# A change to a kernel

A Trainium2 kernel in raw Bass. Each change is traced through the code before it is run; then its result is given, and at the end why.

## The inputs

From the reference program:

~~~python
kernel_name = 'mk_vit_tower_d1_tok_img768_r4_a71a41'
~~~

The reference program's inputs, by name, type and shape:

~~~text
x: float32 [32, 3, 96, 96]
L0_tok_W: float32 [192, 768]
L0_tok_b: float32 [192]
L0_attn_ln1_w: float32 [192]
L0_attn_ln1_b: float32 [192]
L0_attn_ln2_w: float32 [192]
L0_attn_ln2_b: float32 [192]
L0_attn_decay: float32 [192]
L0_attn_first: float32 [192]
L0_attn_Wk_a: float32 [192, 192]
L0_attn_Wv_a: float32 [192, 192]
L0_attn_Wr_a: float32 [192, 192]
L0_attn_Wo_a: float32 [192, 192]
L0_attn_Wk_f: float32 [768, 192]
L0_attn_Wv_f: float32 [192, 768]
L0_attn_Wr_f: float32 [192, 192]
L0_ffn_norm1_w: float32 [192]
L0_ffn_norm1_b: float32 [192]
L0_ffn_qkv_w: float32 [576, 192]
L0_ffn_qkv_b: float32 [576]
L0_ffn_proj_w: float32 [192, 192]
L0_ffn_proj_b: float32 [192]
L0_ffn_norm2_w: float32 [192]
L0_ffn_norm2_b: float32 [192]
L0_ffn_w_gate: float32 [192, 8]
L0_ffn_W1: float32 [8, 192, 768]
L0_ffn_b1: float32 [8, 768]
L0_ffn_W2: float32 [8, 768, 192]
L0_ffn_b2: float32 [8, 192]
~~~

## The kernel

This version passes the check below. Parts that the changes do not touch are left out, as marked.

~~~python
from contextlib import ExitStack
import concourse.bass as bass
from concourse import mybir
F32 = mybir.dt.float32
I32 = mybir.dt.int32
U32 = mybir.dt.uint32
ALU = mybir.AluOpType
ACT = mybir.ActivationFunctionType
AX = mybir.AxisListType
B, NT, C = 32, 36, 192
TOK = B * NT
PD = 768
KP = PD // 128
G = 4
GI = B // G
GT = GI * NT
T = 96
GTILES = GT // T
TILES = TOK // T
C1 = C - 128
HID = 768
HB = HID // 128
NH, HD = 12, 16
HS = 3
NS = NH // HS
E = 8
MT = (2 * TOK + E * 127) // 128
# ... lines 28 to 47 left out
VAT = {name: 2 * i for i, name in enumerate(CHAN)}
# ... lines 49 to 59 stand in the diff
        for p in pairs[1:]:
            out.append([("score", p), ("value", p - 1)])
        out.append([("value", pairs[-1])])
        return out
    def back(g):
        return [[("proj", g), ("stats", "g", g)], [("apply", "g", g), ("turn", "g", g), ("logits", g)]]
    def weave(*lists):
        out, n = [], max(len(x) for x in lists)
        at = [0] * len(lists)
        for i in range(n):
            for k, x in enumerate(lists):
                while at[k] < (i + 1) * len(x) / n:
                    out += x[at[k]]
                    at[k] += 1
# ... lines 74 to 83 stand in the diff
    return s
WKV_PARTS = 7
def jobs_of(step):
    kind, x = step[0], step[-1]
    tiles = range(GTILES * x, GTILES * (x + 1))
    if kind == "tok":
        return [("tok", t) for t in tiles]
    if kind == "turn":
        return [("turn", step[1], x, b) for b in range(2)]
    if kind == "kvr":
# ... lines 94 to 101 stand in the diff
        return [("s", x), ("v", x)]
# ... lines 103 to 105 left out
        return [("proj", t) for t in tiles]
    if kind == "logits":
# ... lines 108 to 118 stand in the diff
    STEPS = schedule()
# ... lines 120 to 123 left out
    APPLIED = [s[1:] for s in STEPS if s[0] == "apply"]
    TURNED = [s[1:] for s in STEPS if s[0] == "turn"]
    assert LNS and len(set(JOBS)) == len(JOBS)
    ctx = ExitStack()
    with ctx:
        def sb(name, shape, dt=F32):
            return ctx.enter_context(nc.sbuf_tensor(name, shape, dt))
        def sem(name):
            return ctx.enter_context(nc.semaphore(name))
        ARENA = 2 * E * HID + E * HB * C
# ... lines 134 to 146 left out
        W2 = arena[:, 2 * E * HID:ARENA].rearrange("p (e n) -> p e n", e=E)
        patch = sb("patch", [128, G * KP * GT])
        XP = patch[:, :].rearrange("p (g k t) -> p g k t", g=G, k=KP)
        KE = [patch[:, i * GI * NH * NT:(i + 1) * GI * NH * NT] for i in range(2)]
        ffn = sb("ffn", [128, HB * GT + GTILES * C + 2 * HID])
        KF = ffn[:, 0:HB * GT].rearrange("p (m t) -> p m t", m=HB)
# ... lines 153 to 160 left out
        HTB = KVRW[:, :, :].rearrange("p b n -> p (b n)").rearrange("p (r b t) -> p r b t", r=2, b=2)
# ... lines 162 to 168 left out
        H = sb("h", [T, TILES, C])
        X = sb("x", [T, TILES, C])
        XH = sb("xh", [T, 2 * GTILES, C])
        HT = sb("ht", [128, 2, 2, GT])
        ST = sb("st", [T, TILES, 6])
        MV = sb("mv", [T, TILES, 2])
        VA = sb("va", [T, G, 2, GTILES])
        RS = sb("rs", [T, G, 2, GTILES])
        QT = sb("qt", [128, 2, 2, GT + 32])
        KT = sb("kt", [128, 2, 2, GT])
        HR = sb("hr", [128, 2, 2, 2 * HS * NT])
        VE = sb("ve", [108, 2, 2 * C])
        S = sb("s", [128, 2, NH * NT])
        MX = sb("mx", [128, 2, NH])
        SUM = sb("sum", [128, 2, NH])
        RI = sb("ri", [128, 2, NH])
        PT = sb("pt", [108, 2, 512])
        O = sb("o", [128, 2, C])
        OT = sb("ot", [128, 2, 2, GT])
        LG = sb("lg", [T, TILES, E])
# ... lines 189 to 194 left out
        patch_loaded = [sem(f"patch_loaded{g}") for g in range(G)]
# ... lines 196 to 201 left out
        wu_ready = sem("wu_ready")
# ... lines 203 to 248 stand in the diff
            eng.wait_ge(bank_full[b], n + 1)
# ... lines 250 to 256 stand in the diff
            a, n = CAT[name]
            return CO[0:rows, a:a + n]
# ... lines 259 to 264 stand in the diff
            def then(self, ins):
                self.n += 1
                ins.then_inc(self.s, 1)
            def settle(self):
                self.eng.wait_ge(self.s, self.n)
            def step(self, ins):
                self.then(ins)
                self.settle()
        def bc(ap, shape):
            return ap.to_broadcast(shape)
# ... lines 275 to 282 left out
        def group_tiles(g):
            return range(GTILES * g, GTILES * (g + 1))
# ... lines 285 to 289 left out
        NC2 = 2 * TILES
        ONEB = rcarve(NC2 * 128).rearrange("p (i b) -> p i b", b=128)
        RT = rcarve(NC2 * 2 * MT).rearrange("p (i a) -> p i a", a=2 * MT)
# ... lines 293 to 296 left out
        def qcarve(n, where="q"):
            whole = (QT if where == "q" else KT)[:, :, :, :].rearrange("p a b t -> p (a b t)")
            qat[where] += n
            assert qat[where] <= whole.shape[1]
            return whole[:, qat[where] - n:qat[where]]
# ... lines 302 to 309 left out
        def fcarve(n):
# ... lines 311 to 317 stand in the diff
        IG, IS, EJI = (fcarve(MT).bitcast(I32) for _ in range(3))
        HSB = [fcarve(HID) for _ in range(2)]
        HST = [fcarve(HID) for _ in range(2)]
        xh_dram = nc.dram_tensor("xh_scratch", [TOK, C], F32).ap()
        block = ctx.enter_context(nc.Block())
        @block.sync
        def _(sp):
            def load(name, dst, src):
                sp.dma_start(dst, src).then_inc(loaded[name], 16)
            load("tokw", TOKW, tokw)
            for g in range(G):
                sp.dma_start(XP[:, g], xp[:, g]).then_inc(patch_loaded[g], 16)
# ... lines 330 to 348 left out
            for n, (kind, g) in enumerate(APPLIED):
                if kind == "g":
# ... lines 351 to 357 stand in the diff
            sp.wait_ge(scattered, 16 * MT)
        @block.gpsimd
        def _(pool):
# ... lines 361 to 367 left out
            ch.settle()
# ... lines 369 to 375 stand in the diff
                    n = 2 if step[1] in "ab" else 1
                    pool.wait_ge(var_ready, nstat + 1)
                    src = VA[:, g, 0:n, :].rearrange("p a t -> p (a t)")
                    dst = RS[:, g, 0:n, :].rearrange("p a t -> p (a t)")
# ... lines 380 to 387 stand in the diff
                    pool.wait_ge(xb_ready, nxb + 1)
                    nxb += 1
# ... lines 390 to 415 stand in the diff
                        rows = 128 if b == 0 else C1
                        src = HTB[0:rows, gg % 2, b, 2 * NT * q:2 * NT * (q + 1)].rearrange("p (a t) -> p a t", a=2)
# ... lines 418 to 448 stand in the diff
        def _(act):
            ch = Chain(act, act_step)
# ... lines 451 to 457 stand in the diff
                if kind == "turn":
# ... lines 459 to 461 left out
                    for b in range(2):
                        rows = 128 if b == 0 else C1
                        job = ("turn", step[1], g, b)
                        ps = full(act, job)
# ... lines 466 to 474 stand in the diff
                        act.wait_ge(wu_ready, 1)
                    for w in range(3):
                        for b in range(2):
# ... lines 478 to 487 left out
                            elif w == 1:
                                ins = A(dst(V[c]), src, ACT.Identity)
# ... lines 490 to 498 stand in the diff
                        nexp += 1
                        if what == "p":
                            A(P3, P3, ACT.Exp).then_inc(exp_ready, 1)
                        elif what in ("e2f", "e2b"):
                            x = here(E2F if what == "e2f" else E2B)
                            A(x, x, ACT.Exp).then_inc(exp_ready, 1)
                        else:
# ... lines 506 to 520 stand in the diff
                        ps = full(act, ("rv", t))
                        A(TH[0:T, i, :], ps[0:T, 0:C], ACT.Tanh, scale=0.5).then_inc(th_ready, 1)
                if kind == "qk":
                    for n, dst in (("q", QT), ("k", KT)):
                        if n == "q" and g >= 2:
                            full(act, ("s", (g - 1) * GI // 2 - 1))
                        if n == "k" and g >= 2:
                            act.wait_ge(ke_ready, g - 1)
                        for b in range(2):
                            rows = 128 if b == 0 else C1
                            job = (n, g, b)
# ... lines 532 to 542 stand in the diff
                    job = ("pt", p)
                    ps = full(act, job)
# ... lines 545 to 552 stand in the diff
                    if q == 0 and gg >= 2:
                        full(act, ("proj", GTILES * (gg - 1) - 1))
                    for b in range(2):
                        rows = 128 if b == 0 else C1
# ... lines 557 to 580 stand in the diff
                for i in range(2):
# ... lines 582 to 595 stand in the diff
            TTR, TS, STT, CP, RED = dve.tensor_tensor, dve.tensor_scalar, dve.scalar_tensor_tensor, dve.tensor_copy, dve.tensor_reduce
# ... lines 597 to 603 left out
            dve.sem_inc(wu_ready, 1)
            dve.wait_ge(loaded["tokb"], 16)
            def tok(g):
                for t in group_tiles(g):
# ... lines 608 to 614 stand in the diff
                    ch.then(dve.bn_stats(ST[:, t, :], src[:, t, :]))
# ... lines 616 to 621 left out
                if kind in "ab":
# ... lines 623 to 625 left out
                    dve.sem_inc(var_ready, 1)
                else:
                    ins.then_inc(var_ready, 1)
            def apply(kind, g):
# ... lines 630 to 647 left out
                if kind in "ab":
# ... lines 649 to 651 left out
                    if kind == "b":
                        dve.sem_inc(xb_ready, 1)
# ... lines 654 to 658 left out
            def wkv(c, part):
# ... lines 660 to 662 left out
# ... lines 663 to 669 stand in the diff
# ... lines 670 to 701 left out
                if part == 6:
                    ch.step(STT(p[1], here(er), 1.0, p[0], ALU.add, ALU.mult))
                    ch.step(dve.reciprocal(p[0], p[1]))
                    TTR(dense(Z[c]), t1, p[0], ALU.mult).then_inc(z_ready, 1)
                    dve.wait_ge(z_ready, c + 1)
            def wo(g):
                for t in group_tiles(g):
# ... lines 709 to 716 stand in the diff
                    ps = full(dve, ("rv", t))
# ... lines 718 to 720 left out
# ... lines 721 to 730 stand in the diff
                ch.step(RED(MX[:, p % 2, :], ps, AX.X, ALU.max))
                if p >= 2:
# ... lines 733 to 756 stand in the diff
                for t in group_tiles(g):
# ... lines 758 to 769 stand in the diff
                for t in group_tiles(g):
                    ch.then(dve.max_index(TIX[:, t, :], TOP[:, t, :], LG[:, t, :]))
                ch.settle()
            for step in STEPS:
# ... lines 774 to 780 left out
                elif kind == "wkv":
# ... lines 782 to 789 stand in the diff
                    value(x)
# ... lines 791 to 798 left out
            dve.sem_inc(top_ready, 1)
# ... lines 800 to 826 left out
            ch.step(dve.tensor_tensor_scan(END[:, 0:E], const_("ones", T)[:, 0:E], TE8[:, 0:E], 0.0, ALU.mult, ALU.add))
# ... lines 828 to 834 stand in the diff
# ... lines 835 to 847 left out
            dve.sem_inc(table_ready, 1)
# ... lines 849 to 857 stand in the diff
# ... lines 858 to 860 left out
            dve.sem_inc(gm_ready, 1)
            dve.wait_ge(base_ready, G)
# ... lines 863 to 881 stand in the diff
                for i in range(2):
# ... lines 883 to 898 stand in the diff
            mm = pe.matmul
            def begin(job):
                b, n = PLACE[job]
                if n:
                    pe.wait_ge(bank_free[b], n)
                return banks[:, b, :]
            def end(ins, job):
                ins.then_inc(bank_full[PLACE[job][0]], 1)
# ... lines 907 to 923 left out
            for step in STEPS:
# ... lines 925 to 932 left out
                elif kind == "turn":
                    pe.wait_ge(xh_ready, APPLIED.index(step[1:]) + 1)
                    for b in range(2):
# ... lines 936 to 938 left out
                        for i in range(GTILES):
                            ins = pe.transpose(ps[0:rows, T * i:T * (i + 1)], XH[:, GTILES * (g % 2) + i, 128 * b:128 * b + rows], ident[0:T, 0:T])
# ... lines 941 to 947 stand in the diff
                            lo, n = C * w + 128 * b, 128 if b == 0 else C1
                            base = 0 if b == 0 else C1 * (g % 2)
                            end(over_channels(ps[base:base + n, 0:GT], h_(g, 0, GT), w_(KVRW, lo, lo + n), None), ("kvr", g, w, b))
                elif kind == "wo":
# ... lines 952 to 955 left out
                    for i, t in enumerate(group_tiles(g)):
                        ps = begin(("wo", t))
# ... lines 958 to 969 stand in the diff
                        over_channels(ps[0:T, 0:C], w_(RFW, 0, C), h_(g, T * i, T * (i + 1)), None)
                        if i == 0:
                            pe.wait_ge(kf_ready, HB * (nth + 1))
                        for m in range(HB):
                            ins = mm(ps[0:T, C:2 * C], KF[:, m, T * i:T * (i + 1)], VFW[:, m, :], start=(m == 0), stop=(m == HB - 1))
# ... lines 975 to 981 stand in the diff
                            rows = 128 if b == 0 else C1
                            lo = C * w + 128 * b
                            end(over_channels(ps[0:rows, 0:GT], h_(g, 0, GT, HTB), w_(QKVW, lo, lo + rows), None), (n, g, b))
# ... lines 985 to 991 stand in the diff
# ... lines 992 to 1002 left out
                elif kind == "value":
# ... lines 1004 to 1007 left out
                    for s in range(NS):
# ... lines 1009 to 1028 stand in the diff
                        o1 = OT[0:C1, g % 2, 1, T * i:T * (i + 1)]
# ... lines 1030 to 1036 stand in the diff
                    end(ins, ("lg", g))
# ... lines 1038 to 1040 left out
            end(mm(ps[0:T, T:2 * T], const_("ones", T), M12[:, :], start=True, stop=True), ("rank",))
# ... lines 1042 to 1101 stand in the diff
    n, kind, g = steps.index(step), step[1], step[2]
# ... lines 1103 to 1109 stand in the diff
    import numpy as np
# ... lines 1111 to 1142 left out
        "b2": np.tile(a["L0_ffn_b2"], (TILES, 1)),
# ... lines 1144 to 1153 left out
~~~

## The check

Each version is built for the chip and then run in the instruction-level simulator with its race detector on. The run must end, and the outputs must be finite and agree with the reference within bounds. A version can fail by a data race, a semaphore race, a deadlock, NaN or inf, wrong values, a read of memory that it has not written, or a refusal by the build. The simulator fills memory that was never written with NaN and refuses most reads of bytes that still belong to an earlier tile.

## Change 1, to the kernel above

~~~diff
--- before.py
+++ after.py
@@ -49,11 +49,13 @@
 def schedule():
     def front(g):
         return [("tok", g), ("stats", "a", g), ("apply", "a", g), ("turn", "a", g), ("kvr", g)]
-    def ffn(g):
-        return [[("wo", g), ("stats", "2", g)], [("apply", "2", g), ("turn", "2", g)], [("ff", g)],
-                [("stats", "b", g)]]
+    def ffn(g, h):
+        return [[("wo", g), ("stats", "2", g)], [("wo", h), ("stats", "2", h)],
+                [("apply", "2", g), ("turn", "2", g)], [("kf", g)],
+                [("apply", "2", h), ("turn", "2", h)], [("rv", g)], [("kf", h)], [("stats", "b", g)],
+                [("rv", h)], [("stats", "b", h)]]
     def keys(g):
-        return [[("apply", "b", g)], [("turn", "b", g), ("qk", g)]]
+        return [[("apply", "b", g)], [("turn", "b", g), ("qk", g)], [("spread", g)]]
     def attention(g):
         pairs = range(GI // 2 * g, GI // 2 * (g + 1))
         out = [[("score", pairs[0])]]
@@ -74,10 +76,11 @@
         return out
     def wkv(c):
         return [[("wkv", c, i)] for i in range(WKV_PARTS)]
-    s = front(0) + front(1)
-    s += weave(wkv(0), [[x] for x in front(2) + front(3)])
-    s += weave(wkv(1), ffn(0) + keys(0), ffn(1) + keys(1))
-    s += weave(ffn(2), ffn(3), attention(0) + back(0))
+    (tok0, *ln0, kvr0), (tok1, *ln1, kvr1), (tok2, *ln2, kvr2), (tok3, *ln3, kvr3) = (front(g) for g in range(G))
+    s = [tok0, tok1] + ln0 + [tok2] + ln1 + [kvr0, tok3, kvr1]
+    s += weave(wkv(0), [[x] for x in ln2 + ln3[:-1] + [kvr2, ln3[-1], kvr3]])
+    s += weave(wkv(1), ffn(0, 1) + keys(0) + keys(1))
+    s += weave(ffn(2, 3), attention(0) + back(0))
     s += weave(keys(2), attention(1) + back(1))
     s += weave(keys(3), attention(2) + back(2))
     s += weave(attention(3) + back(3))
@@ -94,8 +97,10 @@
         return [("kvr", x, w, b) for w in range(3) for b in range(2)]
     if kind == "wo":
         return [("wo", t) for t in tiles]
-    if kind == "ff":
-        return [("kf", x, m) for m in range(HB)] + [("rv", t) for t in tiles]
+    if kind == "kf":
+        return [("kf", x, m) for m in range(HB)]
+    if kind == "rv":
+        return [("rv", t) for t in tiles]
     if kind == "qk":
         return [(n, x, b) for n in ("q", "k") for b in range(2)]
     if kind == "score":
@@ -108,11 +113,15 @@
         return [("lg", x)]
     return []
 def moe_jobs():
-    out = [("rank",), ("gturn",)] + [("b2", t) for t in range(TILES)] + [("list",), ("xt", 0), ("h", 0, 0), ("h", 0, 1)]
+    out = [("rank",), ("gturn",), ("list",)] + [("b2", t) for t in range(TILES)]
+    out += [("xt", 0), ("xt", 1), ("h", 0, 0), ("h", 0, 1)]
     for j in range(MT):
+        out += [("ht", j, 0), ("ht", j, 1)]
         if j + 1 < MT:
-            out += [("xt", j + 1), ("h", j + 1, 0), ("h", j + 1, 1)]
-        out += [("ht", j, 0), ("ht", j, 1), ("y", j)]
+            out += [("h", j + 1, 0), ("h", j + 1, 1)]
+        if j + 2 < MT:
+            out.append(("xt", j + 2))
+        out.append(("y", j))
     return out
 def build(nc, xp, chan, const, tokw, tokb, kvrw, wow, kfw, rfw, vfw, qkvw, projw, projb, gatew,
           w1a, w1b, w2, b2, out):
@@ -203,46 +212,29 @@
         var_ready = sem("var_ready")
         rstd_ready = sem("rstd_ready")
         xh_ready = sem("xh_ready")
-        ht_ready = sem("ht_ready")
-        kvr_ready = sem("kvr_ready")
         diff_ready = sem("diff_ready")
         exp_ready = sem("exp_ready")
         z_ready = sem("z_ready")
-        x1_ready = sem("x1_ready")
         hx_ready = sem("hx_ready")
         kf_ready = sem("kf_ready")
         th_ready = sem("th_ready")
         h_ready = sem("h_ready")
         xb_ready = sem("xb_ready")
         xpb_ready = sem("xpb_ready")
-        qk_ready = sem("qk_ready")
         ke_ready = sem("ke_ready")
-        ve_ready = sem("ve_ready")
         hr_ready = sem("hr_ready")
-        sub_ready = sem("sub_ready")
         p_ready = sem("p_ready")
-        ri_ready = sem("ri_ready")
-        pt_ready = sem("pt_ready")
-        o_ready = sem("o_ready")
-        ot_ready = sem("ot_ready")
-        x2_ready = sem("x2_ready")
         base_ready = sem("base_ready")
         xh_stored = sem("xh_stored")
         top_ready = sem("top_ready")
         e2_ready = sem("e2_ready")
         mask_ready = sem("mask_ready")
         gf_ready = sem("gf_ready")
-        gft_ready = sem("gft_ready")
         gm_ready = sem("gm_ready")
         table_ready = sem("table_ready")
         index_ready = sem("index_ready")
-        out_ready = sem("out_ready")
         base_stored = sem("base_stored")
         gathered = sem("gathered")
-        xt_ready = sem("xt_ready")
-        hs_ready = sem("hs_ready")
-        hst_ready = sem("hst_ready")
-        yg_ready = sem("yg_ready")
         scattered = sem("scattered")
         def full(eng, job):
             b, n = PLACE[job]
@@ -250,7 +242,7 @@
             return banks[:, b, :]
         def freed(ins, job):
             ins.then_inc(bank_free[PLACE[job][0]], 1)
-        def after_freed(eng, job):
+        def taken(eng, job):
             b, n = PLACE[job]
             eng.wait_ge(bank_free[b], n + 1)
         def const_(name, rows=128):
@@ -259,6 +251,9 @@
         def chan_(name, b, lo=0, hi=None):
             a = VAT[name] + b
             return CH[lo:(128 if b == 0 else C1) if hi is None else hi, a:a + 1]
+        def turned_(eng, kind, g):
+            for b in range(2):
+                taken(eng, ("turn", kind, g, b))
         class Chain:
             def __init__(self, eng, s):
                 self.eng, self.s, self.n = eng, s, 0
@@ -311,7 +306,8 @@
             fat[0] += n
             assert fat[0] <= ffn.shape[1]
             return ffn[:, fat[0] - n:fat[0]]
-        XG, YG = ([qcarve(C, "k") for _ in range(2)] for _ in range(2))
+        XG = [qcarve(C, "k") for _ in range(3)]
+        YG = [S[:, i, 0:C] for i in range(2)]
         XT = [fcarve(256).rearrange("p (b t) -> p b t", b=2) for _ in range(2)]
         LST = fcarve(2 * MT)
         LT2 = fcarve(2 * MT).rearrange("p (a j) -> p a j", a=2)
@@ -351,7 +347,9 @@
                     sp.wait_ge(xh_ready, n + 1)
                     sp.dma_start(xh_dram[GT * g:GT * (g + 1), :].rearrange("(t p) c -> p t c", p=T),
                                  XH[:, GTILES * (g % 2):GTILES * (g % 2 + 1), :]).then_inc(xh_stored, 16)
-            sp.wait_ge(out_ready, TILES + 1)
+            sp.wait_ge(gm_ready, 1)
+            for t in range(TILES):
+                taken(sp, ("b2", t))
             sp.dma_start(out[0:TOK, :].rearrange("(t p) c -> p t c", p=T), H[:, :, :]).then_inc(base_stored, 16)
             sp.dma_start(out[TOK:TOK + 128, :], O[:, 0, :]).then_inc(base_stored, 16)
             sp.wait_ge(base_stored, 32)
@@ -369,7 +367,7 @@
             pool.sem_inc(cleared, 1)
             pool.wait_ge(loaded["const"], 16)
             pool.wait_ge(loaded["projb"], 16)
-            nstat = nx1 = nxb = nqk = nx2 = 0
+            nstat = nxb = 0
             for step in STEPS:
                 kind, g = step[0], step[-1]
                 if kind == "stats":
@@ -380,8 +378,8 @@
                     pool.tensor_tensor(dst, src, const_("power", T)[:, 0:n * GTILES], ALU.pow).then_inc(rstd_ready, 1)
                     nstat += 1
                 if kind == "stats" and step[1] == "2":
-                    pool.wait_ge(x1_ready, nx1 + 1)
-                    nx1 += 1
+                    for t in group_tiles(g):
+                        taken(pool, ("wo", t))
                     sl = slice(GTILES * g, GTILES * (g + 1))
                     pool.tensor_tensor(H[:, sl, :], H[:, sl, :], X[:, sl, :], ALU.add).then_inc(hx_ready, 1)
                 if kind == "apply" and step[1] == "b":
@@ -390,26 +388,9 @@
                     sl = slice(GTILES * g, GTILES * (g + 1))
                     pool.tensor_tensor(X[:, sl, :], X[:, sl, :], bc(PROJB[:, :].unsqueeze(1), [T, GTILES, C]),
                                        ALU.add).then_inc(xpb_ready, 1)
-                if kind == "qk":
-                    pool.wait_ge(qk_ready, 2 * (nqk + 1))
-                    nqk += 1
-                    if g == 0:
-                        full(pool, ("tok", TILES - 1))
-                    if g >= 2:
-                        full(pool, ("s", (g - 1) * GI // 2 - 1))
-                    for b, heads in ((0, 8), (1, 4)):
-                        rows = 128 if b == 0 else C1
-                        at_ = 0 if b == 0 else GI * 8 * NT
-                        ke = KE[g % 2][0:rows, at_:at_ + GI * heads * NT].rearrange("p (i h t) -> p i h t", i=GI, h=heads)
-                        src = KT[0:rows, g % 2, b, :].rearrange("p (i t) -> p i t", i=GI)
-                        for h in range(heads):
-                            m = const_(f"head{b}", rows)[:, h:h + 1]
-                            ch.then(pool.tensor_scalar(ke[:, :, h, :], src, m, None, ALU.mult))
-                    ch.settle()
-                    pool.sem_inc(ke_ready, 1)
                 if kind == "score":
                     gg, q = divmod(g, GI // 2)
-                    pool.wait_ge(ht_ready, 2 * (TURNED.index(("b", gg)) + 1))
+                    turned_(pool, "b", gg)
                     if g >= 2:
                         full(pool, ("v", g - 2))
                     for b in range(2):
@@ -418,31 +399,30 @@
                         dst = HR[0:rows, g % 2, b, :].rearrange("p (a s t) -> p a s t", a=2, s=HS)
                         pool.tensor_copy(dst, bc(src.unsqueeze(2), [rows, 2, HS, NT])).then_inc(hr_ready, 1)
                 if kind == "stats" and step[1] == "g":
-                    pool.wait_ge(x2_ready, nx2 + 1)
-                    nx2 += 1
+                    for t in group_tiles(g):
+                        taken(pool, ("proj", t))
                     sl = slice(GTILES * g, GTILES * (g + 1))
                     pool.tensor_tensor(H[:, sl, :], H[:, sl, :], X[:, sl, :], ALU.add).then_inc(base_ready, 1)
             pool.wait_ge(index_ready, 1)
             pool.wait_ge(xh_stored, 16 * G)
             def gather(j):
-                if j >= 2:
-                    full(pool, ("xt", j - 2))
-                pool.indirect_dma_start(XG[j % 2], None, xh_dram[:, :],
+                if j >= 3:
+                    full(pool, ("xt", j - 3))
+                pool.indirect_dma_start(XG[j % 3], None, xh_dram[:, :],
                                         bass.IndirectOffsetOnAxis(ap=IG[:, j:j + 1], axis=0)).then_inc(gathered, 16)
-                pool.wait_ge(gathered, 16 * (j + 1))
             def scatter(j):
-                pool.wait_ge(yg_ready, j + 1)
+                taken(pool, ("y", j))
                 if j == 0:
                     pool.wait_ge(base_stored, 32)
                 else:
                     pool.wait_ge(scattered, 16 * j)
                 pool.indirect_dma_start(out[:, :], bass.IndirectOffsetOnAxis(ap=IS[:, j:j + 1], axis=0),
                                         YG[j % 2], None, compute_op=ALU.add).then_inc(scattered, 16)
-            gather(0)
-            gather(1)
+            for j in range(3):
+                gather(j)
             for j in range(MT):
-                if j + 2 < MT:
-                    gather(j + 2)
+                if j + 3 < MT:
+                    gather(j + 3)
                 scatter(j)
             pool.wait_ge(scattered, 16 * MT)
         @block.scalar
@@ -451,7 +431,7 @@
             A = act.activation
             act.wait_ge(loaded["chan"], 16)
             act.wait_ge(cleared, 1)
-            nturn = nexp = 0
+            nexp = 0
             affine = {"a": ("ln1_w", "ln1_b"), "2": ("ln2_w", "ln2_b"), "b": ("n1_w", "n1_b"), "g": ("n2_w", "n2_b")}
             for step in STEPS:
                 kind, g = step[0], step[-1]
@@ -466,9 +446,6 @@
                         ht = HTB if step[1] == "b" else HT
                         ins = A(ht[0:rows, g % 2, b, :], ps[0:rows, 0:GT], ACT.Identity, bias=chan_(b_, b), scale=chan_(w, b))
                         freed(ins, job)
-                        after_freed(act, job)
-                        act.sem_inc(ht_ready, 1)
-                    nturn += 1
                 if kind == "kvr":
                     c, half = divmod(g, 2)
                     if g == 0:
@@ -490,9 +467,6 @@
                             else:
                                 ins = A(dst(ER[c]), src, ACT.Exp, scale=-1.0)
                             freed(ins, job)
-                            after_freed(act, job)
-                    ch.settle()
-                    act.sem_inc(kvr_ready, 1)
                 if kind == "wkv" and step[2] in EXPS:
                     for what in EXPS[step[2]]:
                         act.wait_ge(diff_ready, nexp + 1)
@@ -506,15 +480,17 @@
                             x = here(E1F if what == "e1f" else E1B)
                             ch.step(A(x[:, 0:CI, :], x[:, 0:CI, :], ACT.Exp, bias=WU[:, 0:1]))
                             A(x[:, CI:IC, :], x[:, CI:IC, :], ACT.Exp, bias=WU[:, 1:2]).then_inc(exp_ready, 1)
-                if kind == "ff":
+                if kind == "kf":
                     if ffs(STEPS, g):
                         full(act, ("rv", GTILES * ffs(STEPS, g)[0] + GTILES - 1))
-                    for m in range(HB):
-                        job = ("kf", g, m)
-                        ps = full(act, job)
-                        freed(A(KF[:, m, :], ps[:, 0:GT], ACT.Relu), job)
-                        after_freed(act, job)
-                        A(KF[:, m, :], KF[:, m, :], ACT.Square).then_inc(kf_ready, 1)
+                    for m in range(HB + 1):
+                        if m < HB:
+                            ps = full(act, ("kf", g, m))
+                            freed(A(KF[:, m, :], ps[:, 0:GT], ACT.Relu), ("kf", g, m))
+                        if m:
+                            taken(act, ("kf", g, m - 1))
+                            A(KF[:, m - 1, :], KF[:, m - 1, :], ACT.Square).then_inc(kf_ready, 1)
+                if kind == "rv":
                     if ffs(STEPS, g):
                         act.wait_ge(h_ready, ffs(STEPS, g)[1])
                     for i, t in enumerate(group_tiles(g)):
@@ -532,11 +508,9 @@
                             ps = full(act, job)
                             ins = A(dst[0:rows, g % 2, b, 0:GT], ps[0:rows, 0:GT], ACT.Identity, bias=chan_(n + "_b", b))
                             freed(ins, job)
-                            after_freed(act, job)
-                        act.sem_inc(qk_ready, 1)
                 if kind == "score":
                     p = step[1]
-                    act.wait_ge(sub_ready, p + 1)
+                    taken(act, ("s", p))
                     A(S[:, p % 2, :], S[:, p % 2, :], ACT.Exp, scale=HD ** -0.5).then_inc(p_ready, 1)
                 if kind == "value":
                     p = step[1]
@@ -545,8 +519,6 @@
                     if p >= 2:
                         full(act, ("pv", p - 2))
                     freed(A(PT[:, p % 2, :], ps[0:108, :], ACT.Copy), job)
-                    after_freed(act, job)
-                    act.sem_inc(pt_ready, 1)
                     job = ("ot", p)
                     ps = full(act, job)
                     gg, q = divmod(p, GI // 2)
@@ -557,24 +529,18 @@
                         src = ps[0:rows, 128 * b:128 * b + 128].rearrange("p (a q) -> p a q", a=2)[:, :, 0:NT]
                         dst = OT[0:rows, gg % 2, b, 2 * NT * q:2 * NT * (q + 1)].rearrange("p (a q) -> p a q", a=2)
                         ins = A(dst, src, ACT.Identity, bias=chan_("v_b", b))
-                        if b == 0:
-                            ch.step(ins)
-                        else:
+                        if b == 1:
                             freed(ins, job)
-                    after_freed(act, job)
-                    act.sem_inc(ot_ready, 1)
             act.wait_ge(top_ready, 1)
             A(DD[:, 0:TILES], DD[:, 0:TILES], ACT.Exp).then_inc(e2_ready, 1)
-            act.wait_ge(out_ready, TILES + 1)
+            act.wait_ge(gm_ready, 1)
             def turned(j):
                 job = ("xt", j)
                 ps = full(act, job)
                 if j >= 2:
                     full(act, ("h", j - 2, 1))
-                ch.step(A(XT[j % 2][:, 0, :], ps[:, 0:128], ACT.Identity, bias=chan_("n2_b", 0), scale=chan_("n2_w", 0)))
+                A(XT[j % 2][:, 0, :], ps[:, 0:128], ACT.Identity, bias=chan_("n2_b", 0), scale=chan_("n2_w", 0))
                 freed(A(XT[j % 2][0:C1, 1, :], ps[0:C1, 128:256], ACT.Identity, bias=chan_("n2_b", 1), scale=chan_("n2_w", 1)), job)
-                after_freed(act, job)
-                act.sem_inc(xt_ready, 1)
             def gelu(j):
                 if j >= 2:
                     full(act, ("ht", j - 2, 1))
@@ -582,14 +548,13 @@
                     job = ("h", j, i)
                     ps = full(act, job)
                     freed(A(HSB[j % 2][:, 384 * i:384 * (i + 1)], ps[:, 0:384], ACT.Gelu), job)
-                    after_freed(act, job)
-                    act.sem_inc(hs_ready, 1)
             turned(0)
+            turned(1)
             gelu(0)
-            for j in range(MT):
+            for j in range(1, MT):
+                gelu(j)
                 if j + 1 < MT:
                     turned(j + 1)
-                    gelu(j + 1)
         @block.vector
         def _(dve):
             ch = Chain(dve, dve_step)
@@ -608,7 +573,7 @@
                     ps = full(dve, ("tok", t))
                     freed(TTR(H[:, t, :], ps[0:T, 0:C], TOKB[:, :], ALU.add), ("tok", t))
                 for t in group_tiles(g):
-                    after_freed(dve, ("tok", t))
+                    taken(dve, ("tok", t))
             def stats(kind, g):
                 src = H if kind in "ab" else X
                 for t in group_tiles(g):
@@ -663,7 +628,10 @@
                 t1, t2 = dense(MF[:, 0:WN]), dense(MB[:, 0:WN])
                 rev = slice(None, None, -1)
                 if part == 0:
-                    dve.wait_ge(kvr_ready, 2 * (c + 1))
+                    for g in (2 * c, 2 * c + 1):
+                        for w in range(3):
+                            for b in range(2):
+                                taken(dve, ("kvr", g, w, b))
                     ch.then(dve.tensor_tensor_scan(MF[:, 0:WL], W[:, 0:WL], k[:, 0:WL], FAR, ALU.add, ALU.max))
                     ch.step(dve.tensor_tensor_scan(MB[:, 0:WL][:, rev], W[:, 0:WL][:, rev], k[:, 0:WL][:, rev], FAR, ALU.add, ALU.max))
                 if part == 1:
@@ -709,8 +677,7 @@
                     ps = full(dve, ("wo", t))
                     freed(TTR(X[:, t, :], ps[0:T, 0:C], X[:, t, :], ALU.add), ("wo", t))
                 for t in group_tiles(g):
-                    after_freed(dve, ("wo", t))
-                dve.sem_inc(x1_ready, 1)
+                    taken(dve, ("wo", t))
             nth, nff, nproj = [0], [0], [0]
             def ff(g):
                 for i, t in enumerate(group_tiles(g)):
@@ -721,10 +688,25 @@
                 nff[0] += 1
                 dve.wait_ge(hx_ready, nff[0])
                 for i, t in enumerate(group_tiles(g)):
-                    after_freed(dve, ("rv", t))
+                    taken(dve, ("rv", t))
                     ch.then(STT(H[:, t, :], TH[0:T, i, :], 0.5, H[:, t, :], ALU.mult, ALU.add))
                 ch.settle()
                 dve.sem_inc(h_ready, 1)
+            def spread(g):
+                if g == 0:
+                    full(dve, ("tok", TILES - 1))
+                if g >= 2:
+                    full(dve, ("s", (g - 1) * GI // 2 - 1))
+                for b, heads in ((0, 8), (1, 4)):
+                    taken(dve, ("k", g, b))
+                    rows = 128 if b == 0 else C1
+                    at_ = 0 if b == 0 else GI * 8 * NT
+                    ke = KE[g % 2][0:rows, at_:at_ + GI * heads * NT].rearrange("p (i h t) -> p i h t", i=GI, h=heads)
+                    src = KT[0:rows, g % 2, b, :].rearrange("p (i t) -> p i t", i=GI)
+                    for h in range(heads):
+                        ins = TS(ke[:, :, h, :], src, const_(f"head{b}", rows)[:, h:h + 1], None, ALU.mult)
+                        if (b, h) == (1, 3):
+                            ins.then_inc(ke_ready, 1)
             def score(p):
                 ps = full(dve, ("s", p))[:, 0:NH * NT].rearrange("p (h k) -> p h k", h=NH)
                 e = S[:, p % 2, :].rearrange("p (h k) -> p h k", h=NH)
@@ -733,24 +715,22 @@
                     full(dve, ("pt", p - 2))
                     full(dve, ("pv", p - 2))
                 freed(TTR(e, ps, bc(MX[:, p % 2, :].unsqueeze(2), [128, NH, NT]), ALU.subtract), ("s", p))
-                after_freed(dve, ("s", p))
-                dve.sem_inc(sub_ready, 1)
                 pv = full(dve, ("v", p))[0:108, 0:2 * C].rearrange("p (a c) -> p a c", a=2)
                 freed(TTR(VE[:, p % 2, :].rearrange("p (a c) -> p a c", a=2), pv,
                           bc(const_("slab", 108).unsqueeze(1), [108, 2, C]), ALU.mult), ("v", p))
-                after_freed(dve, ("v", p))
-                dve.sem_inc(ve_ready, 1)
+            def value(p):
+                e = S[:, p % 2, :].rearrange("p (h k) -> p h k", h=NH)
                 dve.wait_ge(p_ready, p + 1)
                 ch.step(RED(SUM[:, p % 2, :], e, AX.X, ALU.add))
                 ch.step(dve.reciprocal(RI[:, p % 2, :], SUM[:, p % 2, :]))
-            def value(p):
-                ps = full(dve, ("pv", p))[:, 0:C].rearrange("p (h d) -> p h d", h=NH)
+                ps = full(dve, ("pv", p))
                 if p >= 2:
                     full(dve, ("ot", p - 2))
-                freed(TTR(O[:, p % 2, :].rearrange("p (h d) -> p h d", h=NH), ps,
-                          bc(RI[:, p % 2, :].unsqueeze(2), [128, NH, HD]), ALU.mult), ("pv", p))
-                after_freed(dve, ("pv", p))
-                dve.sem_inc(o_ready, 1)
+                for a in range(2):
+                    r = slice(64 * a, 64 * a + 64)
+                    ins = TTR(O[r, p % 2, :].rearrange("p (h d) -> p h d", h=NH), ps[r, C * a:C * (a + 1)].rearrange("p (h d) -> p h d", h=NH),
+                              bc(RI[r, p % 2, :].unsqueeze(2), [64, NH, HD]), ALU.mult)
+                freed(ins, ("pv", p))
             def proj(g):
                 nproj[0] += 1
                 dve.wait_ge(xpb_ready, projs(STEPS, g))
@@ -758,12 +738,11 @@
                     ps = full(dve, ("proj", t))
                     freed(TTR(X[:, t, :], ps[0:T, 0:C], X[:, t, :], ALU.add), ("proj", t))
                 for t in group_tiles(g):
-                    after_freed(dve, ("proj", t))
-                dve.sem_inc(x2_ready, 1)
+                    taken(dve, ("proj", t))
             def logits(g):
                 ps = full(dve, ("lg", g))[0:T, 0:GTILES * E].rearrange("p (t e) -> p t e", e=E)
                 freed(CP(LG[:, GTILES * g:GTILES * (g + 1), :], ps), ("lg", g))
-                after_freed(dve, ("lg", g))
+                taken(dve, ("lg", g))
                 for t in group_tiles(g):
                     ch.then(dve.max(TOP[:, t, :], LG[:, t, :]))
                 ch.settle()
@@ -782,8 +761,10 @@
                     wkv(step[1], step[2])
                 elif kind == "wo":
                     wo(x)
-                elif kind == "ff":
+                elif kind == "rv":
                     ff(x)
+                elif kind == "spread":
+                    spread(x)
                 elif kind == "score":
                     score(x)
                 elif kind == "value":
@@ -828,7 +809,7 @@
             ch.step(TTR(BASE[:, 0:E], END[:, 0:E], TE8[:, 0:E], ALU.subtract))
             ch.step(TS(BASE[:, 0:E], BASE[:, 0:E], 128.0, None, ALU.mult))
             freed(TTR(sf, ps[0:T, 0:T].rearrange("p (t e) -> p t e", e=E), et(TOTC[:, :]).rearrange("p e t -> p t e"), ALU.add), ("rank",))
-            after_freed(dve, ("rank",))
+            taken(dve, ("rank",))
             ch.step(TTR(sf, sf, bc(BASE[:, 0:E].unsqueeze(1), [T, TILES, E]), ALU.add))
             for c, m in enumerate((m1, m2)):
                 ch.step(TTR(tmp, m, sf, ALU.mult))
@@ -849,9 +830,19 @@
             ch.step(TTR(EJC[:, :, :], bc(iota[:, 0:MT].unsqueeze(2), [T, MT, E]), bc(END[:, 0:E].unsqueeze(1), [T, MT, E]), ALU.is_ge))
             ch.step(RED(EJ[:, :], EJC[:, :, :], AX.X, ALU.add))
             ch.step(TS(EJI[0:T, :], EJ[:, :], float(E - 1), None, ALU.min))
+            ps = full(dve, ("list",))
+            freed(CP(LST[:, :], ps[:, 0:2 * MT]), ("list",))
+            taken(dve, ("list",))
+            ch.then(TS(LT2[:, 0, :], LST[:, 0:MT], -1.0, 0.0, ALU.add, ALU.max))
+            ch.then(TS(LT2[:, 1, :], LST[:, 0:MT], 0.0, const_("spare"), ALU.is_equal, ALU.mult))
+            ch.settle()
+            ch.then(CP(IG[:, :], LT2[:, 0, :]))
+            ch.then(STT(IS[:, :], LST[:, 0:MT], -1.0, LT2[:, 1, :], ALU.add, ALU.add))
+            ch.settle()
+            dve.sem_inc(index_ready, 1)
             ps = full(dve, ("gturn",))
             freed(CP(GFT[:, :], ps[0:T, 0:T]), ("gturn",))
-            after_freed(dve, ("gturn",))
+            taken(dve, ("gturn",))
             for t in range(TILES):
                 ch.then(TS(GM[:, t, :], GFT[:, :], const_("tile", T)[:, t:t + 1], None, ALU.mult))
             ch.then(dve.memset(O[:, 0, :], 0.0))
@@ -863,19 +854,6 @@
             for t in range(TILES):
                 ps = full(dve, ("b2", t))
                 freed(TTR(H[:, t, :], ps[0:T, 0:C], H[:, t, :], ALU.add), ("b2", t))
-                after_freed(dve, ("b2", t))
-                dve.sem_inc(out_ready, 1)
-            dve.sem_inc(out_ready, 1)
-            ps = full(dve, ("list",))
-            freed(CP(LST[:, :], ps[:, 0:2 * MT]), ("list",))
-            after_freed(dve, ("list",))
-            ch.then(TS(LT2[:, 0, :], LST[:, 0:MT], -1.0, 0.0, ALU.add, ALU.max))
-            ch.then(TS(LT2[:, 1, :], LST[:, 0:MT], 0.0, const_("spare"), ALU.is_equal, ALU.mult))
-            ch.settle()
-            ch.then(CP(IG[:, :], LT2[:, 0, :]))
-            ch.then(STT(IS[:, :], LST[:, 0:MT], -1.0, LT2[:, 1, :], ALU.add, ALU.add))
-            ch.settle()
-            dve.sem_inc(index_ready, 1)
             def hst(j):
                 if j >= 2:
                     full(dve, ("y", j - 2))
@@ -883,16 +861,12 @@
                     job = ("ht", j, i)
                     ps = full(dve, job)
                     freed(CP(HST[j % 2][:, 384 * i:384 * (i + 1)], ps[:, 0:384]), job)
-                    after_freed(dve, job)
-                    dve.sem_inc(hst_ready, 1)
             for j in range(MT):
                 hst(j)
                 if j >= 2:
                     dve.wait_ge(scattered, 16 * (j - 1))
                 ps = full(dve, ("y", j))
                 freed(TS(YG[j % 2], ps[:, 0:C], LST[:, MT + j:MT + j + 1], None, ALU.mult), ("y", j))
-                after_freed(dve, ("y", j))
-                dve.sem_inc(yg_ready, 1)
         @block.tensor
         def _(pe):
             ident = const_("ident")
@@ -941,7 +915,7 @@
                         end(ins, job)
                 elif kind == "kvr":
                     need("kvrw")
-                    pe.wait_ge(ht_ready, 2 * (TURNED.index(("a", g)) + 1))
+                    turned_(pe, "a", g)
                     for w in range(3):
                         for b in range(2):
                             ps = begin(("kvr", g, w, b))
@@ -958,12 +932,13 @@
                         z0 = Z[c][:, GT * half + T * i:GT * half + T * (i + 1)]
                         z1 = Z[c][base:base + C1, CI * NT + T * i:CI * NT + T * (i + 1)]
                         end(over_channels(ps[0:T, 0:C], w_(WOW, 0, C, base), (z0, z1), None), ("wo", t))
-                elif kind == "ff":
+                elif kind == "kf":
                     need("kfw", "rfw", "vfw")
-                    pe.wait_ge(ht_ready, 2 * (TURNED.index(("2", g)) + 1))
+                    turned_(pe, "2", g)
                     for m in range(HB):
                         ps = begin(("kf", g, m))
                         end(over_channels(ps[:, 0:GT], h_(g, 0, GT), w_(KFW, 128 * m, 128 * (m + 1)), None), ("kf", g, m))
+                elif kind == "rv":
                     nth = ffs(STEPS, g)[1] if ffs(STEPS, g) else 0
                     for i, t in enumerate(group_tiles(g)):
                         ps = begin(("rv", t))
@@ -975,7 +950,7 @@
                         end(ins, ("rv", t))
                 elif kind == "qk":
                     need("qkvw")
-                    pe.wait_ge(ht_ready, 2 * (TURNED.index(("b", g)) + 1))
+                    turned_(pe, "b", g)
                     for w, n in enumerate("qk"):
                         for b in range(2):
                             ps = begin((n, g, b))
@@ -985,7 +960,9 @@
                 elif kind == "score":
                     p = g
                     gg, q = divmod(p, GI // 2)
-                    pe.wait_ge(ke_ready, qks(STEPS, gg))
+                    pe.wait_ge(ke_ready, gg + 1)
+                    for b in range(2):
+                        taken(pe, ("q", gg, b))
                     ps = begin(("s", p))
                     for a in range(2):
                         i = 2 * q + a
@@ -1009,20 +986,22 @@
                         ins = pe.transpose(ps[0:108, 128 * s:128 * (s + 1)], S[:, p % 2, 108 * s:108 * (s + 1)], ident)
                     end(ins, ("pt", p))
                     ps = begin(("pv", p))
-                    pe.wait_ge(pt_ready, p + 1)
-                    pe.wait_ge(ve_ready, p + 1)
-                    for a in range(2):
-                        for s in range(NS):
-                            ins = mm(ps[64 * a:64 * a + 64, 48 * s:48 * (s + 1)], PT[:, p % 2, 128 * s + 64 * a:128 * s + 64 * a + 64],
-                                     VE[:, p % 2, C * a + 48 * s:C * a + 48 * (s + 1)], start=True, stop=True)
+                    taken(pe, ("pt", p))
+                    taken(pe, ("v", p))
+                    ve = VE[:, p % 2, :].rearrange("p (a c) -> p a c", a=2)
+                    po = ps[:, 0:2 * C].rearrange("p (a c) -> p a c", a=2)
+                    for s in range(NS):
+                        ins = mm(po[:, :, 48 * s:48 * (s + 1)], PT[:, p % 2, 128 * s:128 * (s + 1)],
+                                 ve[:, :, 48 * s:48 * (s + 1)], start=True, stop=True)
                     end(ins, ("pv", p))
-                    pe.wait_ge(o_ready, p + 1)
+                    taken(pe, ("pv", p))
                     ps = begin(("ot", p))
                     pe.transpose(ps[:, 0:128], O[:, p % 2, 0:128], ident)
                     end(pe.transpose(ps[0:C1, 128:256], O[:, p % 2, 128:C], ident), ("ot", p))
                 elif kind == "proj":
                     need("projw")
-                    pe.wait_ge(ot_ready, GI // 2 * (g + 1))
+                    for p in range(GI // 2 * g, GI // 2 * (g + 1)):
+                        taken(pe, ("ot", p))
                     for i, t in enumerate(group_tiles(g)):
                         ps = begin(("proj", t))
                         o0 = OT[:, g % 2, 0, T * i:T * (i + 1)]
@@ -1030,7 +1009,7 @@
                         end(over_channels(ps[0:T, 0:C], w_(PROJW, 0, C), (o0, o1), None), ("proj", t))
                 elif kind == "logits":
                     need("gatew")
-                    pe.wait_ge(ht_ready, 2 * (TURNED.index(("g", g)) + 1))
+                    turned_(pe, "g", g)
                     ps = begin(("lg", g))
                     for i in range(GTILES):
                         ins = over_channels(ps[0:T, E * i:E * (i + 1)], w_(GATEW, 0, E), h_(g, T * i, T * (i + 1)), None)
@@ -1042,60 +1021,62 @@
             pe.wait_ge(gf_ready, 1)
             ps = begin(("gturn",))
             end(pe.transpose(ps[0:T, 0:T], GF[:, :], ident[0:T, 0:T]), ("gturn",))
+            pe.wait_ge(table_ready, 1)
+            ps = begin(("list",))
+            for i in range(NC2):
+                ins = mm(ps[:, 0:2 * MT], ONEB[:, i, :], RT[:, i, :], start=(i == 0), stop=(i == NC2 - 1))
+            end(ins, ("list",))
             pe.wait_ge(gm_ready, 1)
             need("b2")
             for t in range(TILES):
                 ps = begin(("b2", t))
                 end(mm(ps[0:T, 0:C], GM[:, t, :], B2[:, :], start=True, stop=True), ("b2", t))
-            pe.wait_ge(table_ready, 1)
-            ps = begin(("list",))
-            for i in range(NC2):
-                ins = mm(ps[:, 0:2 * MT], ONEB[:, i, :], RT[:, i, :], start=(i == 0), stop=(i == NC2 - 1))
-            end(ins, ("list",))
             need("w1a", "w1b", "w2")
-            def up(j, e):
+            def turn_tokens(j):
                 pe.wait_ge(gathered, 16 * (j + 1))
                 ps = begin(("xt", j))
-                pe.transpose(ps[:, 0:128], XG[j % 2][:, 0:128], ident)
-                end(pe.transpose(ps[0:C1, 128:256], XG[j % 2][:, 128:C], ident), ("xt", j))
-                pe.wait_ge(xt_ready, j + 1)
+                pe.transpose(ps[:, 0:128], XG[j % 3][:, 0:128], ident)
+                end(pe.transpose(ps[0:C1, 128:256], XG[j % 3][:, 128:C], ident), ("xt", j))
+            def up(j):
+                e = expert[j] = pe.value_load(EJI[0:1, j:j + 1], min_val=0, max_val=E - 1)
+                taken(pe, ("xt", j))
                 for i in range(2):
                     ps = begin(("h", j, i))
                     mm(ps[:, 0:384], XT[j % 2][:, 0, :], W1A[:, bass.ds(e, 1), 384 * i:384 * (i + 1)], start=True, stop=False)
                     end(mm(ps[:, 0:384], XT[j % 2][0:C1 + 1, 1, :], W1B[0:C1 + 1, bass.ds(e, 1), 384 * i:384 * (i + 1)],
                            start=False, stop=True), ("h", j, i))
-            def down(j, e):
+            def turn_hidden(j):
                 for i in range(2):
-                    pe.wait_ge(hs_ready, 2 * j + i + 1)
+                    taken(pe, ("h", j, i))
                     ps = begin(("ht", j, i))
                     for k in range(3):
                         at_ = 384 * i + 128 * k
                         ins = pe.transpose(ps[:, 128 * k:128 * (k + 1)], HSB[j % 2][:, at_:at_ + 128], ident)
                     end(ins, ("ht", j, i))
+            def down(j):
                 ps = begin(("y", j))
                 for k in range(HB):
                     if k % 3 == 0:
-                        pe.wait_ge(hst_ready, 2 * j + k // 3 + 1)
-                    ins = mm(ps[:, 0:C], HST[j % 2][:, 128 * k:128 * (k + 1)], W2[:, bass.ds(e, 1), C * k:C * (k + 1)],
+                        taken(pe, ("ht", j, k // 3))
+                    ins = mm(ps[:, 0:C], HST[j % 2][:, 128 * k:128 * (k + 1)], W2[:, bass.ds(expert[j], 1), C * k:C * (k + 1)],
                              start=(k == 0), stop=(k == HB - 1))
                 end(ins, ("y", j))
-            def expert(j):
-                return pe.value_load(EJI[0:1, j:j + 1], min_val=0, max_val=E - 1)
-            e_next = expert(0)
-            up(0, e_next)
+            expert = {}
+            turn_tokens(0)
+            turn_tokens(1)
+            up(0)
             for j in range(MT):
-                e_now = e_next
+                turn_hidden(j)
                 if j + 1 < MT:
-                    e_next = expert(j + 1)
-                    up(j + 1, e_next)
-                down(j, e_now)
+                    up(j + 1)
+                if j + 2 < MT:
+                    turn_tokens(j + 2)
+                down(j)
 EXPS = {1: ("e1f", "e2f", "e1b", "e2b"), 2: ("p",)}
 def ffs(steps, g):
-    order = [s[-1] for s in steps if s[0] == "ff"]
+    order = [s[-1] for s in steps if s[0] == "rv"]
     n = order.index(g)
     return (order[n - 1], n) if n else None
-def qks(steps, g):
-    return [s[-1] for s in steps if s[0] == "qk"].index(g) + 1
 def projs(steps, g):
     return [s[-1] for s in steps if s[0] == "apply" and s[1] == "b"].index(g) + 1
 def ht_readers(steps, step):
@@ -1103,7 +1084,7 @@
     if kind == "b":
         return [("v", (g - 1) * GI // 2 - 1)] if g >= 2 else [("kvr", G - 1, 2, 1)]
     for s in reversed(steps[:n]):
-        if s[0] in ("kvr", "ff", "logits") and s[-1] % 2 == g % 2:
+        if s[0] in ("kvr", "rv", "logits") and s[-1] % 2 == g % 2:
             return [jobs_of(s)[-1]]
     return []
 def kernel(**inputs):
~~~

### Trace

1. The diff, in order.
- `schedule`: "ff" splits into "kf" and "rv", two groups interleave, keys gains "spread", and the front order changes.
- `jobs_of` and `moe_jobs`: new PSUM job order (list before b2, xt two ahead).
- Semaphores: ht_ready, kvr_ready, x1/x2_ready, qk_ready, sub/ve/ri/pt/o/ot_ready, gft_ready, out_ready, xt/hs/hst/yg_ready are removed. `taken` waits on `bank_free` from any engine.
- XG goes from 2 to 3 slots in KT, and YG moves into S.
- sp waits gm_ready and every b2 `taken`.
- Pool: key spreading moves to DVE. `gather` loses `pool.wait_ge(gathered, 16 * (j + 1))` and runs three deep.
- ACT: no self waits, a Relu/Square pipeline, OT and XT halves without a step.
- DVE: `spread`, the sum moved to `value`, a split O write, list before gturn.
- PE: pv becomes three 128-row matmuls, and the MoE order changes.

2. Job order against PE order. `moe_jobs` gives rank, gturn, list, b2 0..11, xt0, xt1, h0, then per j: ht j, h j+1, xt j+2, y j. PE issues rank, gturn, list, b2, `turn_tokens(0)`, `turn_tokens(1)`, `up(0)`, then turn_hidden, up(j+1), turn_tokens(j+2), down. At j=0 that is ht0, h1, xt2, y0. With MT = (2304+1016)//128 = 25, j=23 gives ht23, h24, y23, and j=24 gives ht24, y24. Both lists agree.

3. Could `taken` be met by the wrong increment? Job n of bank b adds to `bank_free[b]` once, and PE's `begin` for the bank's next job waits for it first. So value n+1 comes only from job n, and later increments only raise it. The cross-engine use is ordered.

4. ACT in the MoE part: turned0, turned1, gelu0, gelu1, turned2, gelu2, ..., turned24, gelu24. PE makes h1 before xt2, so the orders agree. XT[j%2] reuse waits `full(act, ("h", j - 2, 1))`, and HSB reuse waits ht j-2. No cycle appears here.

5. kf/rv: the order is kf0, turn(2,1), rv0, kf1, rv1. KF has one copy, and ACT's kf1 waits for the last rv of group 0. PE's rv waits `HB * (nth + 1)`: 6, then 12. In the ACT loop m=0 does Relu only, m=1 does Relu 1 then Square 0 after `taken`, and m=6 does Square 5. That makes six increments. `ht_readers` looks for "rv", the last HT reader; kf of the same group comes earlier on PE.

6. `hx_ready`: pool does stats "2" for 0, 1, 2, 3, and ff runs 0, 1, 2, 3, so `nff` matches. Pool's H += X follows `taken` on each wo tile.

7. `spread`: DVE takes ("k", g, b) before reading KT. KE[0] for g=2 waits for s 3, and g=3 waits for s 7. KT rewrite at g=2 waits for ke_ready 1. The increment sits at (1,3), the last of 8+4 operations. Does it cover the eleven before? The Trainium skill's TensorE clock-gate page states ACT and DVE queues are strict FIFO, and the increment is on an engine instruction. The same argument serves the OT halves, the XT halves and the two O halves. No same-engine consumer reads those outputs unsettled. It rests on FIFO completion in the detector, a smaller risk.

8. pv: lhsT is PT[108, 128], rhs is [108, 2, 48], and the output is [128, 2, 48] in one bank with 2C = 384 fp32 = 1536 B. Each matmul has start=True and its own columns, so cleared bits harm nothing. DVE reads rows 0:64 at columns 0:192 and rows 64:128 at 192:384. These are the wanted diagonal pieces, and all of O is written. VE comes through `taken` v and PT through `taken` pt.

9. S and p_ready: `score(p)` no longer waits for exp, but `value(p)` waits `p_ready` p+1 before RED. score(p+2) comes after value(p), so S[p%2] is not overwritten early.

10. Tail tables: PE's list waits table_ready, and DVE reads list and then gturn, both already issued by PE. index_ready follows the IG and IS settle. YG is 192 of 432 columns of S; reuse waits `scattered` 16(j-1). The ones row of XT is written in lines left out.

11. Gather buffers: XG[j%3] is reused only after `full(pool, ("xt", j - 3))`. Slot data is protected against an early overwrite. The question is the landing side.

12. Can PE's gather wait be met by another gather? Before, gather(j) ended with `pool.wait_ge(gathered, 16 * (j + 1))`, so only one was in flight. Now `for j in range(3): gather(j)` issues gathers 0, 1, 2 with nothing between; gather(0..2) has no `full` wait. All three carry `.then_inc(gathered, 16)` on one semaphore. PE's first wait is `pe.wait_ge(gathered, 16 * (j + 1))` = 16.

13. The 16 is sixteen separate +1s from engines finishing independently. The Trainium skill's DMA page says that two DMAs in flight on one semaphore let a wait for 16(k+1) pass before DMA k has landed, since DMA k+1's early completions fill the count, and that DMAs on one queue are not ordered. Example: 10 from gather 0 and 6 from gather 1 reach 16, while PE transposes XG[0]. Likewise 32 may be met with gather 2's share.

14. Does another line close it? In turn_tokens(0) the wait on gathered is the only link to XG[0]. Pool's next waits are `full` of xt 0 in gather(3), which itself follows that PE read, and `taken` y 0. Neither orders gather 1 behind gather 0. At a middle trip, gather(5) waits xt 2, which implies only the ambiguous count 48, waited for while gather 3 may be open. Nothing closes it.

15. Other shared DMA semaphores: base_stored is waited only at the full 32, xh_stored only at 16*G, and each scatter j≥1 waits 16*j before issue. Those remain unambiguous, unlike gathered.

16. Ranking: the gathered fault exists on every build of this program, since three gathers are always issued unordered against partial-count waits. The resulting unordered read of XG would be a data race, but the ambiguous wait is its root and is met first. The FIFO reliance in step 7 ranks lower. The forecast is a semaphore race on `gathered`.

Verdict before the run: it fails with a semaphore race (chance of passing: 10 in 100).

### Result

The version failed with a semaphore race.

~~~text
SemaphoreRace: PE (I-3779) waits for semaphore $167 gathered >= 16, which can be met by Pool (I-270) (incremented it to 16) and also by Pool (I-276) (incremented it to 48): on hardware the wait may pass after either.
~~~

## Trying a fix

Steps 12 to 14 found it. PE (I-3779) is the `gathered >= 16` wait; Pool (I-270), reaching 16, and Pool (I-276), reaching 48, fit gathers 0 and 2. Each XG slot needs its own semaphore, because restoring Pool's wait would undo the gathers in flight.

~~~diff
--- before.py
+++ after.py
@@ -235,5 +235,5 @@
         index_ready = sem("index_ready")
         base_stored = sem("base_stored")
-        gathered = sem("gathered")
+        gathered = [sem(f"gathered{i}") for i in range(3)]
         scattered = sem("scattered")
         def full(eng, job):
@@ -410,5 +410,5 @@
                     full(pool, ("xt", j - 3))
                 pool.indirect_dma_start(XG[j % 3], None, xh_dram[:, :],
-                                        bass.IndirectOffsetOnAxis(ap=IG[:, j:j + 1], axis=0)).then_inc(gathered, 16)
+                                        bass.IndirectOffsetOnAxis(ap=IG[:, j:j + 1], axis=0)).then_inc(gathered[j % 3], 16)
             def scatter(j):
                 taken(pool, ("y", j))
@@ -1034,5 +1034,5 @@
             need("w1a", "w1b", "w2")
             def turn_tokens(j):
-                pe.wait_ge(gathered, 16 * (j + 1))
+                pe.wait_ge(gathered[j % 3], 16 * (j // 3 + 1))
                 ps = begin(("xt", j))
                 pe.transpose(ps[:, 0:128], XG[j % 3][:, 0:128], ident)
~~~

Gather j is number `j // 3` on its slot's semaphore, and gather j+3 follows `full(pool, ("xt", j))`, hence PE's wait for j. Each wait therefore counts only finished earlier gathers and its own. Two semaphores are added where many were removed. What remains is a fault in the expert loop that the first one hid, such as the reliance on completion order in step 7; scatters stay one at a time. A pass is likely. Chance of passing: 88 in 100.

The patched version passed the check.

The pass confirms the cause and the forecast. Giving each slot its own semaphore cures the fault: a wait can no longer be met by another slot's gather. No order is added, and three gathers still go out without a Pool wait, so the price is two more semaphores. No printed line shows another place to mend. The patched version was not run on a chip, and the run does not prove completion order there.

## Why change 1 failed

The deciding rule is in the Trainium skill's DMA page: a DMA's 16 is made of increments from engines that finish independently, so with two DMAs in flight on one semaphore a count can fill before the first has landed. The earlier kernel used the same wait values, but Pool's wait after each gather kept one in flight. The same page reports stale reads on trn2 from this sharing, so on a chip PE could transpose stale data from an XG slot.

The trace in hindsight. The forecast was right, and steps 12 to 14 decided it. Step 1's "ACT: no self waits" is too wide: the new kf loop keeps `taken(act, ("kf", g, m - 1))`, a wait on ACT's own release, as step 5 itself uses. Step 1's "three 128-row matmuls" is a miscount: `NS = NH // HS` is 12 // 3 = 4, so pv becomes four matmuls of 48 columns per half, which cover the 192 columns. Step 15's claim about xh_stored holds for the printed lines only, since part of the XH writer is left out; step 10's ones row of XT is likewise unprinted. The patched version's pass leaves steps 2 to 11 without an objection from the check, the FIFO reliance of step 7 included. It does not settle the chip there.

To carry over. When a change removes the issuer's wait between DMAs so that several are in flight, check that no two open ones increment the semaphore a consumer waits on at a partial count; either let the consumer wait for the total of all the open ones, or give each in-flight slot its own semaphore and confirm that the slot's next DMA is issued after the consumer's wait or after the DMAs that this wait counts have completed.
